# A change to a kernel

A Trainium2 kernel in raw Bass. Each change is traced through the code before it is run; then its result is given, and at the end why.

## The kernel

This version passes the check below. Parts that the changes do not touch are left out, as marked.

~~~python
import math
from contextlib import ExitStack
import concourse.bass as bass
from concourse import mybir
F32 = mybir.dt.float32
F32R = mybir.dt.float32r
I32 = mybir.dt.int32
ACT = mybir.ActivationFunctionType
ALU = mybir.AluOpType
AX = mybir.AxisListType
P = 128
EPS = 1e-5
GATE_FLOOR = 0.25
def adaln_block(nc, x, w1, w2t, b2, mask, u1, v1, u2, v2, b1_main, b1_tail, b2f, ct, wmod, out):
    NB, TOK, D = x.shape
    FB = D // P
    TT = TOK // P
    R = u1.shape[1]
    RB = R // P
    INTER = u2.shape[0]
    IB = -(-INTER // P)
    HALF = 512
    NH = D // HALF
    width = [min(P, INTER - P * i) for i in range(IB)]
    assert width[-1] == P // 2 and TOK == HALF and IB % 2 == 0 and NB % 2 == 0 and RB == 2
    REACH = 70
    def band_cols(s):
        return max(0, P * s - REACH), min(D, P * (s + 1) + REACH)
    off_band = []
    for s in range(FB):
        lo_c, hi_c = band_cols(s)
        for a, e in ((0, lo_c), (hi_c, D)):
# ... lines 33 to 38 stand in the diff
    x_tiles = x.rearrange("b (n p) d -> b n p d", p=P)
    out_tiles = out.rearrange("b (n p) d -> b n p d", p=P)
    x2_dram = nc.dram_tensor("x2_dram", [NB, TOK, D], F32, kind="Internal").ap()
    x2_tiles = x2_dram.rearrange("b (n p) d -> b n p d", p=P)
    pt_dram = nc.dram_tensor("pt_dram", [NB, P, 2, RB, TOK], F32, kind="Internal").ap()
    ga_dram = nc.dram_tensor("ga_dram", [NB, 1, D], F32, kind="Internal").ap()
    gb_dram = nc.dram_tensor("gb_dram", [NB, 1, D], F32, kind="Internal").ap()
    gbb2_dram = nc.dram_tensor("gbb2_dram", [NB, 1, D], F32, kind="Internal").ap()
    with ExitStack() as ctx:
        def sem(name):
            return ctx.enter_context(nc.semaphore(name))
        bank = ctx.enter_context(nc.psum_tensor("bank", [P, 8, HALF], F32))
        def nbytes(shape):
            return -(-math.prod(shape[1:]) * 4 // 32) * 32
        def tiles_from(at, *tiles):
            made = []
            for name, shape, *dt in tiles:
                made.append(nc.alloc_sbuf_tensor_at(name, shape, dt[0] if dt else F32, offset=at))
                at += nbytes(shape)
            return made, at
        RING = 12
        B1_AT = 1152
        LOW = B1_AT + nbytes([P, IB, 2])
        RAW_AT = LOW + 2 * nbytes([P, RB, 2 * INTER])
        PT_AT = RAW_AT + nbytes([P, TT, D])
        U2_AT = PT_AT + nbytes([P, TT, D])
        (b1_sb,), _ = tiles_from(B1_AT, ("b1_sb", [P, IB, 2]))
        (attn_hi, attn_lo), LENT_AT = tiles_from(
# ... lines 67 to 84 stand in the diff
        b2f_rows = c_pad[0:FB * NB].rearrange("p k c -> p (k c)")[:, 0:P]
        gbb2_rows = b2f_rows
        (xs0, xs2, nrm, pt_st), WM_AT = tiles_from(
# ... lines 88 to 93 stand in the diff
        (u1_lo,), _ = tiles_from(WM_AT, ("u1_lo", [P, FB, R], F32R))
        (h_hi, h_lo), RING_END = tiles_from(
            RING_AT, ("h_hi", [P, RING, TOK], F32R), ("h_lo", [P, RING, TOK], F32R))
        (w2t_sb, wm_first), _ = tiles_from(RING_AT, ("w2t_sb", [P, FB, D]), ("wm_first", [P, FB, HALF]))
        (bn1, minus_half, minus_one, eps, tick, rstd), SBUF_END = tiles_from(
            RING_END, ("bn1", [P, TT, 2, 6]), ("minus_half", [P, TT]), ("minus_one", [P, TT]),
            ("eps", [P, TT]), ("tick", [P, 1]), ("rstd", [P, NT, TT]))
        (v1_hi, v1_lo, x2t, pt, u2_hi, u2_lo, v2_hi, v2_lo, act, act_hi, act_lo, z_hi, z_lo, v2g, gb_bc,
         gbb2_bc), _ = tiles_from(
            LOW, ("v1_hi", [P, RB, 2 * INTER], F32R), ("v1_lo", [P, RB, 2 * INTER], F32R), ("x2t", [P, TT, D]),
            ("pt", [P, 2, 2, RB, TOK], F32R), ("u2_hi", [P, IB, R], F32R), ("u2_lo", [P, IB, R], F32R),
            ("v2_hi", [P, RB, D], F32R), ("v2_lo", [P, RB, D], F32R), ("act", [P, 2, TOK]),
            ("act_hi", [P, 4, TOK], F32R), ("act_lo", [P, 4, TOK], F32R), ("z_hi", [P, RB, TOK], F32R),
            ("z_lo", [P, RB, TOK], F32R), ("v2g", [P, RB, D]), ("gb_bc", [P, D]), ("gbb2_bc", [P, D]))
        (raw,), _ = tiles_from(RAW_AT, ("raw", [P, 3, RB * HALF]))
# ... lines 109 to 122 left out
        attn_hi_ready = sem("attn_hi_ready")
# ... lines 124 to 138 left out
        ga_first = sem("ga_first")
# ... lines 140 to 144 left out
        pick_made = sem("pick_made")
        beta_zeroed = sem("beta_zeroed")
        beta_mm = sem("beta_mm")
        beta_hi_ready = sem("beta_hi_ready")
        beta_lo_ready = sem("beta_lo_ready")
        beta2_mm = sem("beta2_mm")
# ... lines 151 to 156 stand in the diff
        xs_in = [[sem(f"xs_in{p}{n}") for n in range(TT)] for p in range(2)]
        x2_out = [sem(f"x2_out{n}") for n in range(TT)]
        bn1_done = sem("bn1_done")
        mv1_ready = sem("mv1_ready")
        ve_ready = sem("ve_ready")
# ... lines 162 to 166 left out
        hi_ready = sem("hi_ready")
        lo_ready = sem("lo_ready")
        y_done = sem("y_done")
# ... lines 170 to 205 left out
        GH = FB * NB // 2
# ... lines 207 to 253 left out
        for q, (a, e) in enumerate(GROUPS):
            for name, base, at in (("gate", 0, 0), ("up", INTER, UP)):
                whole = (e - a) // P * P
# ... lines 257 to 262 left out
            full, rest = (e - a) // P, (e - a) % P
# ... lines 264 to 266 left out
            if rest:
                for r in range(RB):
                    cols, rows = slice(r * P, (r + 1) * P), slice(r * rest, (r + 1) * rest)
# ... lines 270 to 276 left out
        def raw_part(slot, part):
            _, rows, blocks, n, off, _, _ = part
            if isinstance(rows, int):
                rows = slice(0, rows)
            return raw[rows, slot, off:off + blocks * n].rearrange("p (k n) -> p k n", k=blocks)
        raw_count = []
        seen = [0, 0, 0]
# ... lines 284 to 294 left out
        def _(sp):
            def tile_in_xs(t, n):
                ready, _ = source_in(t, n)
# ... lines 298 to 302 left out
            sp.dma_start(b2_sb[:], b2[:, :]).then_inc(const_in, 16)
# ... lines 304 to 309 left out
            for k in range(FB):
                rows = slice(k * P, (k + 1) * P)
                sp.dma_start(w1_sb[:, k, :], w1[rows, :]).then_inc(w_in[k], 16)
                sp.dma_start(w2t_sb[:, k, :], w2t[rows, :]).then_inc(w_in[k], 16)
# ... lines 314 to 337 left out
            for k in range(FB):
                sp.dma_start(ga_dram[:, 0, k * P:(k + 1) * P], gate_rows[k * NB:(k + 1) * NB, :]).then_inc(ga_out, 16)
            sp.wait_ge(ga_out, 16 * FB)
            def gates_a_in(b, h):
                sp.wait_ge(g_ready, (b - 1) * 8 + h * TT + TT)
                cols = slice(h * HALF, (h + 1) * HALF)
                sp.dma_start(ga_bc[:, cols], ga_dram[b, :, cols].broadcast_to([P, HALF])).then_inc(ga_in[h], 16)
# ... lines 345 to 354 left out
            def raw_load(m):
                if m >= 3:
                    sp.wait_ge(w_ready, m - 2)
                for part in pieces[m]:
                    sp.dma_start(raw_part(m % 3, part), part[0]).then_inc(raw_in[m % 3], 16)
# ... lines 360 to 391 left out
            for b in range(NB):
                if b + 3 < NB:
                    next_x2(NB + b + 3)
                if b == 0:
                    sp.wait_ge(y_done, FB * NB)
# ... lines 397 to 400 left out
                if b == 1:
                    sp.wait_ge(gb_ready, 1)
                    for k in range(FB):
                        sp.dma_start(gb_dram[:, 0, k * P:(k + 1) * P], gate_rows[k * NB:(k + 1) * NB, :]).then_inc(gb_out, 16)
# ... lines 405 to 408 left out
                if b == NB - 2:
                    sp.wait_ge(n_ready, NT * 8)
# ... lines 411 to 420 left out
            def gates_in(b):
# ... lines 422 to 424 left out
                sp.dma_start(gb_bc[:], gb_dram[b].broadcast_to([P, D])).then_inc(gb_in, 16)
                if not at_start(b):
                    sp.wait_ge(x2_biased, b * 8)
                sp.dma_start(gbb2_bc[:], gbb2_dram[b].broadcast_to([P, D])).then_inc(gbb2_in, 16)
# ... lines 429 to 458 left out
        def _(pe):
# ... lines 460 to 468 left out
            for k in range(FB):
                pe.wait_ge(w_in[k], 32)
                if k == FB - 1:
                    pe.wait_ge(flag_known, 1)
                    dense = nc.tensor.value_load(dense_flag[0:1, 0:1].bitcast(I32))
# ... lines 474 to 479 left out
            def mod_product(q):
                pe.wait_ge(wm_in[WM_PLACE[q]], 16 * len(before(q)) + 16)
                if q < 2:
                    pe.wait_ge(masked_ready, q + 1)
                elif q < 4:
                    pe.wait_ge(mod_read, q - 1)
# ... lines 486 to 492 stand in the diff
                    j = k % 4
                    last = nc.tensor.matmul(bank[32 * j:32 * j + 32, mod_bank(q), :], c_pad[:, k, :],
                                            wm_chunk(q)[:, k, :], start=(k < 4), stop=(k >= 4),
                                            skip_group_check=True)
# ... lines 497 to 500 left out
            def mod_turn(q):
                pe.wait_ge(mod_rows_ready, q + 1)
                for j in range(4):
                    cols = slice(j * P, (j + 1) * P)
                    last = nc.tensor.transpose(bank[:, mod_bank(q), cols], mod_rows[:, q % 2, cols], ident[:])
                last.then_inc(mod_turned, 1)
            def turn(t, k):
                i = t * FB + k
                if k % 4 == 0:
                    pe.wait_ge(n_ready, t * 8 + k + 4)
# ... lines 511 to 517 stand in the diff
                    last = nc.tensor.transpose(bank[:, turn_bank(i), n * P:(n + 1) * P],
                                               nrm[:, n, k * P:(k + 1) * P], ident[:])
                last.then_inc(turned, 1)
            def shift_product(v, acc, w_hi, w_lo, s, start, stop):
                nc.tensor.matmul(acc, sh_hi[:, v, s, :], w_hi, start=start, stop=False, skip_group_check=True)
                nc.tensor.matmul(acc, sh_hi[:, v, s, :], w_lo, start=False, stop=False, skip_group_check=True)
                return nc.tensor.matmul(acc, sh_lo[:, v, s, :], w_hi, start=False, stop=stop, skip_group_check=True)
            def attn_shift(s, a, e, start, stop):
                h = a // HALF
                return shift_product(0, bank[0:NB, 6 + h, a - h * HALF:e - h * HALF], attn_hi[:, s, a:e],
                                     attn_lo[:, s, a:e], s, start, stop)
            def beta_first_half():
# ... lines 530 to 533 left out
                for part in near[0][:-1]:
                    attn_shift(*part, part == near[0][0], False)
                bias_rows(0)
            def beta_product(h, whole):
                if h == 0:
                    pe.wait_ge(sh_lo_ready, 2)
                else:
                    pe.wait_ge(mod_read, 4)
                    for part in near[1][:-1]:
                        attn_shift(*part, part == near[1][0], False)
                    bias_rows(1)
                if whole:
                    if h == 0:
                        pe.wait_ge(dn_lo, len(off_band))
                    for part in far[h]:
                        attn_shift(*part, False, False)
                attn_shift(*near[h][-1], False, True).then_inc(beta_mm, 1)
            def bias_rows(h):
                for k in range(h * FB // 2, (h + 1) * FB // 2):
                    cols = slice(k % 4 * P, (k % 4 + 1) * P)
                    nc.tensor.matmul(bank[0:NB, 6 + h, cols], b2_sb[:, k:k + 1].to_broadcast([P, NB]), ident[:],
                                     start=False, stop=False, skip_group_check=True)
# ... lines 556 to 563 left out
            def beta2_turn():
                pe.wait_ge(beta2_row_ready, 1)
                for r in range(RB):
                    last = nc.tensor.transpose(bank[:, 7, R + r * NB:R + (r + 1) * NB],
                                               beta2_row[:, 0, r * P:(r + 1) * P], ident[0:NB, 0:NB])
                last.then_inc(beta2_turned, 1)
            def gate_turn(at, turned_sem):
                nc.tensor.transpose(bank[0:FB * NB, at, 0:P], gate_feat[:].rearrange("p k b -> p (k b)"),
                                    ident[:]).then_inc(turned_sem, 1)
            def first_gates_turn(h):
                pe.wait_ge(mod_placed, 5 + h)
                pe.wait_ge(beta_lo_ready, h + 1)
                nc.tensor.transpose(bank[0:GH, 6 + h, 0:P],
                                    gate_feat[:, h * FB // 2:(h + 1) * FB // 2, :].rearrange("p k b -> p (k b)"),
                                    ident[:]).then_inc(ga_turned, 1)
            def first_gates(h):
                rows = (h + 1) * GH
                pe.wait_ge(ga_rows_ready, h + 1)
                for j in range(4):
                    k = 4 * h + j
                    last = nc.tensor.matmul(bank[:, 6 + h, j * P:(j + 1) * P],
                                            ident[0:rows, k * NB:k * NB + 1].to_broadcast([rows, P]),
# ... lines 586 to 591 stand in the diff
                    pe.wait_ge(gelu_done, b * 8 + u - TT + 1)
                for part in near[h][first:last]:
                    s, a, e = part
                    if n == 0:
                        pe.wait_ge(lo_ready, b * FB + s + 1)
                        if b == 0 and h == 0:
                            pe.wait_ge(attn_lo_ready, BAND_ORDER.index(s) + 1)
                    y_part(b, u, part, part == near[h][0])
            def y_end(b, u, whole):
                n, h = u % TT, u // TT
                if whole:
                    pe.wait_ge(lo_ready, b * FB + FB)
                    if b == 0:
# ... lines 605 to 615 stand in the diff
                y_end(b, u, whole)
            def y_part(b, u, part, start):
                s, a, e = part
# ... lines 619 to 625 stand in the diff
                t = NB + b
                pe.wait_ge(lo_ready, t * FB + k + 1)
                if k == 0:
                    if b < 2:
                        pe.wait_ge(gelu_done, FB * NB - 2 + 2 * b)
                    else:
                        pe.wait_ge(pt_lo_ready, b * 2 - 2)
                slot = (t * FB + k) % RING
                for r in range(RB):
                    cols = slice(r * P, (r + 1) * P)
                    last = three(bank[:, p_bank(b, r), :], u1_hi[:, k, cols], u1_lo[:, k, cols],
                                 h_hi[:, slot, :], h_lo[:, slot, :], k == 0, k == FB - 1)
                last.then_inc(p_step, 1)
            def first_parts(at):
                for u in range(TT):
                    y_near(0, u, at, at + 1)
            def first_batch(whole):
                pe.wait_ge(masked_ready, FB)
                if whole:
                    for n, (s, a, e) in enumerate(off_band):
# ... lines 646 to 648 left out
                    pe.wait_ge(dn_masked, len(off_band))
# ... lines 650 to 671 left out
                beta_product(0, whole)
                mod_product(5)
                mod_turn(4)
                for u in range(TT):
                    y_end(0, u, whole)
                first_gates_turn(0)
                beta_product(1, whole)
                first_gates(0)
                mod_turn(5)
                y(0, 4, whole)
                first_gates_turn(1)
                y(0, 5, whole)
                first_gates(1)
# ... lines 685 to 691 stand in the diff
                q = 5 + b
                turn(b, 4)
                turn(b, 5)
                y_near(b, 0, 0, 4)
# ... lines 696 to 698 left out
                y_end(b, 0, whole)
                y(b, 1, whole)
# ... lines 701 to 703 left out
                y(b, 2, whole)
                if q < NCHUNK:
                    mod_product(q)
                y(b, 3, whole)
                turn(b + 1, 0)
                y(b, 4, whole)
# ... lines 710 to 712 left out
                y(b, 5, whole)
                turn(b + 1, 2)
                y(b, 6, whole)
# ... lines 716 to 718 left out
                y(b, 7, whole)
# ... lines 720 to 768 left out
            def z_product(b, q, j):
# ... lines 770 to 773 left out
                if at_start(b, j == 0):
                    pe.wait_ge(lo_ready, NT * FB)
# ... lines 776 to 786 left out
                else:
                    terms = ((u2_hi, act_hi), (u2_hi, act_lo), (u2_lo, act_hi))
                    for t, (weight, moving) in enumerate(terms):
                        for r in range(RB):
                            rows = slice(r * w, (r + 1) * w)
# ... lines 792 to 795 left out
            def out_product(b):
# ... lines 797 to 802 left out
                for m in range(TT * NH):
# ... lines 804 to 806 left out
                    toks, cols = slice(n * P, (n + 1) * P), slice(h * HALF, (h + 1) * HALF)
# ... lines 808 to 844 left out
        def _(ae):
            ae.wait_ge(const_in, 32)
            ae.wait_ge(zero_made, 1)
            nc.scalar.activation(c_pad[:, :, 0:NB], c_sb[:], ACT.Silu).then_inc(c_ready, 1)
            def norm(t, c, n):
# ... lines 850 to 854 left out
                nc.scalar.activation(nrm[:, n, cols], source(t)[:, n, cols], ACT.Identity, scale=rstd[:, t, n:n + 1],
                                     bias=shift[:, t, n:n + 1]).then_inc(n_ready, 1)
# ... lines 857 to 859 left out
            for n, s in enumerate(BAND_ORDER):
                a, e = band_cols(s)
                ae.wait_ge(masked_ready, n + 1)
                nc.scalar.activation(attn_hi[:, s, a:e], masked[:, s, a:e],
                                     ACT.Copy).then_inc(attn_hi_ready, 1)
            ae.wait_ge(flag_known, 1)
            dense = nc.scalar.value_load(dense_flag[0:1, 0:1].bitcast(I32))
            with nc.scalar.If(dense != 0):
                for n, (s, a, e) in enumerate(off_band):
                    ae.wait_ge(dn_masked, n + 1)
                    nc.scalar.activation(attn_hi[:, s, a:e], masked[:, s, a:e],
                                         ACT.Copy).then_inc(dn_hi, 1)
            def shift_hi(v, part):
                blocks = slice(part * FB // 2, (part + 1) * FB // 2)
                ae.wait_ge(mod_placed, (3, 9)[v] + part)
                nc.scalar.activation(sh_hi[:, v, blocks], sh[:, v, blocks], ACT.Copy).then_inc(sh_hi_ready, 1)
            def hi(t, k):
                i = t * FB + k
                if t == 0 and k == 0:
                    ae.wait_ge(mod_placed, 1)
                    ae.wait_ge(dense_past, 1)
                elif t == 0 and k == 4:
                    ae.wait_ge(mod_placed, 2)
                elif t == NB and k == 0:
                    ae.wait_ge(mod_placed, 8)
                ae.wait_ge(turned, i + 1)
                old = i - RING
                if 0 <= old < NB * FB:
                    ae.wait_ge(y_done, old // FB * 8 + 8)
                elif old >= NB * FB:
                    ae.wait_ge(p_step, old - NB * FB + 1)
                col = (SCALE1 if t < NB else SCALE2) + k
                nc.scalar.activation(h_hi[:, i % RING, :], bank[:, turn_bank(i), :], ACT.Copy,
                                     scale=table[:, t % NB, col:col + 1]).then_inc(hi_ready, 1)
            def gelu(b, u):
                ae.wait_ge(y_done, b * 8 + u + 1)
# ... lines 896 to 900 left out
            def beta_hi(h):
                ae.wait_ge(beta_mm, h + 1)
                if h == 0:
                    ae.wait_ge(beta_zeroed, 1)
                nc.scalar.activation(beta[0:NB, h * HALF:(h + 1) * HALF], bank[0:NB, 6 + h, :],
                                     ACT.Copy).then_inc(beta_hi_ready, 1)
            def first_gates(h):
# ... lines 908 to 913 stand in the diff
                nc.scalar.activation(u1_hi[:, k, :], u1_raw[:, k, :], ACT.Copy).then_inc(u1_hi_ready, 1)
            def pt_hi(b):
                ae.wait_ge(p_step, b * FB + FB)
                if b == 0:
# ... lines 918 to 921 left out
                for r in range(RB):
                    nc.scalar.activation(pt_st[:, 0, r, :], bank[:, p_bank(b, r), :], ACT.Identity,
                                         bias=table[:, b, BETA2 + r:BETA2 + r + 1]).then_inc(pt_hi_ready, 1)
            def weight_hi(m):
                if m == piece_of["u2", 0] - 1:
                    ae.wait_ge(turned, NT * FB)
# ... lines 928 to 930 left out
                for part in pieces[m]:
                    nc.scalar.activation(part[5], raw_part(m % 3, part), ACT.Copy).then_inc(w_hi_ready, 1)
            EARLY = 5
            for k in range(5):
                hi(0, k)
            shift_hi(0, 0)
            hi(0, 5)
            hi(0, 6)
            shift_hi(0, 1)
            hi(0, 7)
# ... lines 941 to 950 left out
            norm(1, 1, 0)
            norm(1, 1, 1)
            hi(1, 0)
            norm(1, 1, 2)
# ... lines 955 to 967 stand in the diff
                gelu(b, 0)
# ... lines 969 to 975 stand in the diff
                split(1)
# ... lines 977 to 982 stand in the diff
                    gelu(b, TT + k)
                    if k == 0:
                        split(3)
            for b in range(NB):
                t = NB + b
                if b == 0:
                    hi(t, 4)
                if b < NB - 1:
                    norm(t + 1, 0, 0)
                if b > 0:
                    hi(t, 4)
# ... lines 994 to 997 left out
                hi(t, 5)
                if b < NB - 1:
                    norm(t + 1, 0, 2)
                hi(t, 6)
                if b < NB - 1:
                    norm(t + 1, 0, 3)
                hi(t, 7)
                if b < NB - 1:
                    for k in range(2):
                        hi(t + 1, k)
                        norm(t + 1, 1, 2 * k)
                        norm(t + 1, 1, 2 * k + 1)
                    hi(t + 1, 2)
                    hi(t + 1, 3)
# ... lines 1012 to 1026 left out
            def act_hi_part(b, q, j):
# ... lines 1028 to 1034 left out
                nc.scalar.activation(act_hi[0:w, slot, :], act[0:w, j % 2, :], ACT.Copy).then_inc(act_hi_ready, 1)
            def v2_hi_part(b, part):
                r, cols = V2_PARTS[part]
                ae.wait_ge(v2_gated, b * 4 + part + 1)
                if part == 0 and not at_start(b):
                    ae.wait_ge(o_mm, b * 8)
                nc.scalar.activation(v2_hi[:, r, cols], v2g[:, r, cols], ACT.Copy).then_inc(v2_hi_ready, 1)
            def batch(b, q, last):
# ... lines 1043 to 1058 left out
                for r in range(RB):
                    if last and r == RB - 1:
                        ae.wait_ge(z_step, b * IB + IB)
                    nc.scalar.activation(z_hi[:, r, :], bank[:, 4 + r, :], ACT.Copy).then_inc(z_hi_ready, 1)
# ... lines 1063 to 1069 left out
        def _(dve):
            steps = [0]
            def link(ins):
                steps[0] += 1
                ins.then_inc(dve_step, 1)
                dve.wait_ge(dve_step, steps[0])
            def stats(t, n):
# ... lines 1077 to 1079 left out
                for h in range(NH):
                    nc.vector.bn_stats(bn1[:, n, h, :], source(t)[:, n, h * HALF:(h + 1) * HALF])\
                        .then_inc(bn1_done, 1)
            def aggregate(t):
                dve.wait_ge(bn1_done, t * 8 + 8)
                nc.vector.memset(tick[:], 0.0)
                for n in range(TT):
                    nc.vector.bn_aggr(mv[:, t, n, :], bn1[:, n, :, :].rearrange("p h s -> p (h s)"))\
                        .then_inc(mv1_ready, 1)
            def add(b, u):
                n, cols = u % TT, slice(u // TT * HALF, (u // TT + 1) * HALF)
                dve.wait_ge(g_ready, b * 8 + u + 1)
                nc.vector.tensor_tensor(xs[b % 3][:, n, cols], g[:, n, :], xs[b % 3][:, n, cols],
                                        ALU.add).then_inc(x2_dve, 1)
            for n in range(TT):
                stats(0, n)
            aggregate(0)
            for n, (s, a, e) in enumerate(off_band):
# ... lines 1098 to 1103 stand in the diff
                                        ALU.mult).then_inc(ready, 1)
            def attn_rest(s, a, e, ready):
                nc.vector.tensor_tensor(attn_lo[:, s, a:e], masked[:, s, a:e], attn_hi[:, s, a:e],
                                        ALU.subtract).then_inc(ready, 1)
            def band_rest(n):
                dve.wait_ge(attn_hi_ready, n + 1)
# ... lines 1110 to 1115 left out
            for n, s in enumerate(BAND_ORDER):
# ... lines 1117 to 1123 left out
            dense = nc.vector.value_load(dense_flag[0:1, 0:1].bitcast(I32))
            with nc.vector.If(dense != 0):
                for n, (s, a, e) in enumerate(off_band):
# ... lines 1127 to 1131 left out
            def clamp_gate(dst):
                v = mod_sum[:]
                nc.vector.tensor_scalar(gate_sign[:], v, 0.0, 2.0, ALU.is_ge, ALU.mult)
                link(nc.vector.scalar_tensor_tensor(gate_size[:], v, -1.0, v, ALU.mult, ALU.max))
                link(nc.vector.tensor_scalar(gate_big[:], gate_size[:], GATE_FLOOR, None, ALU.max))
                return nc.vector.scalar_tensor_tensor(dst, gate_sign[:], -1.0, gate_big[:], ALU.add, ALU.mult)
            def mod_place(q):
# ... lines 1139 to 1143 left out
                nc.vector.tensor_reduce(mod_sum[:], parts, AX.X, ALU.add).then_inc(mod_read, 1)
# ... lines 1145 to 1157 left out
            def shift_lo(v, part):
                blocks = slice(part * FB // 2, (part + 1) * FB // 2)
                dve.wait_ge(sh_hi_ready, 2 * v + part + 1)
                nc.vector.tensor_tensor(sh_lo[:, v, blocks], sh[:, v, blocks], sh_hi[:, v, blocks],
                                        ALU.subtract).then_inc(sh_lo_ready, 1)
            def beta_lo(h):
                dve.wait_ge(beta_hi_ready, h + 1)
                cols = slice(h * HALF, (h + 1) * HALF)
                nc.vector.tensor_tensor(beta[BETA_LO:BETA_LO + NB, cols], bank[0:NB, 6 + h, :], beta[0:NB, cols],
                                        ALU.subtract).then_inc(beta_lo_ready, 1)
# ... lines 1168 to 1180 left out
            def lo(t, k):
                i = t * FB + k
                dve.wait_ge(hi_ready, i + 1)
                col = (SCALE1 if t < NB else SCALE2) + k
# ... lines 1185 to 1187 left out
            def pt_lo(b):
                for r in range(RB):
                    dve.wait_ge(pt_hi_ready, b * 2 + 1 + r)
                    nc.vector.scalar_tensor_tensor(pt_st[:, 1, r, :], bank[:, p_bank(b, r), :],
                                                   table[:, b, BETA2 + r:BETA2 + r + 1], pt_st[:, 0, r, :],
                                                   ALU.add, ALU.subtract).then_inc(pt_lo_ready, 1)
# ... lines 1194 to 1244 left out
            for b in range(1, NB):
# ... lines 1246 to 1257 left out
                elif b == NB - 1:
                    dve.wait_ge(ga_out, 16 * FB)
                    dve.wait_ge(gb_turned, 1)
                    nc.vector.tensor_copy(gate_rows[:], bank[0:FB * NB, 7, 0:P]).then_inc(gb_ready, 1)
# ... lines 1262 to 1279 left out
            nc.vector.tensor_tensor(gbb2_rows, gate_rows[:], b2f_rows, ALU.mult).then_inc(gbb2_ready, 1)
# ... lines 1281 to 1308 left out
            def multiply(b, q, j):
# ... lines 1310 to 1318 left out
                nc.vector.scalar_tensor_tensor(act[0:w, j % 2, :], up, b1_sb[0:w, i, 1:2],
                                               act[0:w, j % 2, :], ALU.add, ALU.mult).then_inc(act_done, 1)
# ... lines 1321 to 1329 left out
            def batch(b, q, last):
# ... lines 1331 to 1340 left out
                for m in range(TT * NH):
# ... lines 1342 to 1345 left out
                    if last and m == TT * NH - 1:
                        for c in range(0, HALF, HALF // 2):
                            piece = x2t[:, n, h * HALF + c:h * HALF + c + HALF // 2]
                            nc.vector.tensor_tensor(piece, bank[:, 6 + m % 2, c:c + HALF // 2], piece,
                                                    ALU.add).then_inc(out_ready, 1)
                    else:
                        nc.vector.tensor_tensor(half, bank[:, 6 + m % 2, :], half, ALU.add).then_inc(out_ready, 1)
# ... lines 1353 to 1365 left out
        def _(pool):
            nc.gpsimd.memset(c_pad[:], 0.0).then_inc(zero_made, 1)
            nc.gpsimd.memset(ident[:], 0.0).then_inc(zero_made, 1)
            nc.gpsimd.memset(minus_half[:], -0.5).then_inc(zero_made, 1)
            nc.gpsimd.memset(eps[:], EPS).then_inc(zero_made, 1)
            nc.gpsimd.memset(pick_raw[:], 0.0).then_inc(zero_made, 1)
            nc.gpsimd.memset(minus_one[:], -1.0).then_inc(zero_made, 1)
            pool.wait_ge(zero_made, 6)
            nc.gpsimd.affine_select(out=ident[:], in_=ident[:], compare_op=ALU.not_equal, fill=1.0, base=0,
                                    pattern=[[-1, P]], channel_multiplier=1).then_inc(consts_made, 1)
            def rstd_and_shift(t):
                pool.wait_ge(mv1_ready, t * 4 + 4)
                nc.gpsimd.tensor_tensor(shift[:, t, :], mv[:, t, :, 0], minus_one[:], ALU.mult).then_inc(minus_ready, 1)
                nc.gpsimd.tensor_tensor(rstd[:, t, :], mv[:, t, :, 1], eps[:], ALU.add).then_inc(ve_ready, 1)
# ... lines 1380 to 1383 left out
                nc.gpsimd.tensor_tensor(shift[:, t, :], shift[:, t, :], rstd[:, t, :],
                                        ALU.mult).then_inc(shift_ready, 1)
            def gated(b, u):
                n, h = u % TT, u // TT
                cols = slice(h * HALF, (h + 1) * HALF)
                pool.wait_ge(gelu_done, b * 8 + u + 1)
                if n == 0:
                    if b == 0:
                        pool.wait_ge(ga_first, h + 1)
                    else:
                        pool.wait_ge(ga_in[h], b * 16)
                nc.gpsimd.tensor_tensor(g[:, n, :], g[:, n, :], ga_bc[:, cols], ALU.mult).then_inc(g_ready, 1)
                if not on_vector(b, u):
                    pool.wait_ge(g_ready, b * 8 + u + 1)
# ... lines 1398 to 1416 stand in the diff
                for n, part in enumerate(pieces[m]):
                    pool.wait_ge(w_hi_ready, sum(len(p) for p in pieces[:m]) + n + 1)
                    if not isinstance(part[1], int) and part[1].start:
                        pool.wait_ge(w_ready, m)
                        pool.wait_ge(half_lo_ready, n)
                    last = nc.gpsimd.tensor_tensor(part[6], raw_part(m % 3, part), part[5], ALU.subtract)
# ... lines 1423 to 1434 left out
            for t in range(NB + 2, NT):
# ... lines 1436 to 1438 left out
            def gate_v2(b):
                pool.wait_ge(v2_in, b * 16 + 16)
                pool.wait_ge(gb_in, b * 16 + 16)
                for part, (r, cols) in enumerate(V2_PARTS):
                    nc.gpsimd.tensor_tensor(v2g[:, r, cols], v2g[:, r, cols], gb_bc[:, cols],
                                            ALU.mult).then_inc(v2_gated, 1)
            def v2_lo_parts(b):
                for part, (r, cols) in enumerate(V2_PARTS):
                    pool.wait_ge(v2_hi_ready, b * 4 + part + 1)
                    nc.gpsimd.tensor_tensor(v2_lo[:, r, cols], v2g[:, r, cols], v2_hi[:, r, cols],
                                            ALU.subtract).then_inc(v2_lo_ready, 1)
            def bias_x2(b):
                pool.wait_ge(gbb2_in, b * 16 + 16)
                for m in range(TT * NH):
# ... lines 1453 to 1456 left out
                    nc.gpsimd.tensor_tensor(half, gbb2_bc[:, h * HALF:(h + 1) * HALF], half,
                                            ALU.add).then_inc(x2_biased, 1)
# ... lines 1459 to 1463 left out
def kernel(**inputs):
# ... lines 1465 to 1471 left out
    whole = inter // P * P
# ... lines 1473 to 1499 left out
~~~

## The check

Each version is built for the chip and then run in the instruction-level simulator with its race detector on. The run must end, and the outputs must be finite and agree with the reference within bounds. A version can fail by a data race, a semaphore race, a deadlock, NaN or inf, wrong values, a read of memory that it has not written, or a refusal by the build. The simulator fills memory that was never written with NaN and refuses most reads of bytes that still belong to an earlier tile. The race detector takes semaphore waits and drains, with what follows from them, as order. Queue order serves between TensorE's matmuls and transposes, except in the row-tile case below; on another engine it does not order a compute instruction's write after an earlier compute instruction's read, whatever the distance. It also counts as data races, when nothing orders them, two engines on one PSUM bank and 32-partition quadrant, reads included; two matmuls from different row tiles of one tiling mode into one bank and quadrant; and two Pool instructions in which different Q7 cores both read or both write the same 16 partitions, the cores being counted from each operand's start partition. A wait on an engine's compute instruction covers its earlier compute instructions. Most reads of SBUF or PSUM bytes last written under another tensor's name are refused, padding included.

## Change 1, to the kernel above

~~~diff
--- before.py
+++ after.py
@@ -33,6 +33,9 @@
             while a < e:
                 off_band.append((s, a, min(a + HALF, e)))
                 a = min(a + HALF, e)
+    KEPT, SPARE = 96, 32
+    CORNERS = [(FB // 2, HALF - REACH, HALF, slice(KEPT, P)), (FB // 2 - 1, HALF, HALF + REACH, slice(0, SPARE))]
+    assert REACH <= KEPT and SPARE == P - KEPT
     SCALE1, SCALE2, BETA2 = 0, FB, 2 * FB
     NCOL = 2 * FB + RB
     BETA_LO = 32
@@ -67,18 +70,18 @@
             LOW, ("attn_hi", [P, FB, D], F32R), ("attn_lo", [P, FB, D], F32R))
         (mask_sb, masked), _ = tiles_from(LOW, ("mask_sb", [P, FB, D]), ("masked", [P, FB, D]))
         off_junk = masked[:, 0, 0:HALF]
-        (xs1, g, ga_bc, beta), MISC1_AT = tiles_from(
-            LENT_AT, ("xs1", [P, TT, D]), ("g", [P, TT, HALF]), ("ga_bc", [P, D]), ("beta", [P, D], F32R))
+        (xs1, g, ga_bc, fold), MISC1_AT = tiles_from(
+            LENT_AT, ("xs1", [P, TT, D]), ("g", [P, TT, HALF]), ("ga_bc", [P, D]), ("fold", [P, NH, HALF], F32R))
         (w1_sb,), _ = tiles_from(LENT_AT, ("w1_sb", [P, FB, D]))
         (sh, sh_hi, sh_lo, off_any, off_max, dense_flag, gate_sign, gate_size), MISC1_END = tiles_from(
             MISC1_AT, ("sh", [P, 2, FB, NB]), ("sh_hi", [P, 2, FB, NB], F32R), ("sh_lo", [P, 2, FB, NB], F32R),
-            ("off_any", [P, len(off_band)]), ("off_max", [P, 1]), ("dense_flag", [P, 1]),
+            ("off_any", [P, len(off_band) + len(CORNERS)]), ("off_max", [P, 1]), ("dense_flag", [P, 1]),
             ("gate_sign", [P, 4, NB]), ("gate_size", [P, 4, NB]))
         NT = 2 * NB
-        (ident, table, c_pad, gate_rows, mod_sum, gate_big, b2_sb, pick_raw, pick, mv, shift), C_AT = tiles_from(
+        (ident, table, c_pad, gate_rows, mod_sum, gate_big, b2_sb, pick_raw, pick, both, mv, shift), C_AT = tiles_from(
             RAW_AT + 3 * nbytes([P, RB * HALF]), ("ident", [P, P]), ("table", [P, NB, NCOL]), ("c_pad", [P, FB, 32]),
             ("gate_rows", [FB * NB, P]), ("mod_sum", [P, 4, NB]), ("gate_big", [P, 4, NB]), ("b2_sb", [P, FB]),
-            ("pick_raw", [P, NB]), ("pick", [P, NB], F32R), ("mv", [P, NT, TT, 2]), ("shift", [P, NT, TT]))
+            ("pick_raw", [P, NB]), ("pick", [P, NB], F32R), ("both", [P, 2 * NB], F32R), ("mv", [P, NT, TT, 2]), ("shift", [P, NT, TT]))
         (gate_feat,), MISC2_END = tiles_from(C_AT, ("gate_feat", [P, FB, NB]))
         (c_sb,), _ = tiles_from(C_AT, ("c_sb", [P, FB, NB]))
         assert MISC1_END <= RAW_AT + 3 * nbytes([P, RB * HALF]) and MISC2_END <= PT_AT
@@ -88,6 +91,9 @@
             PT_AT, ("xs0", [P, TT, D]), ("xs2", [P, TT, D]), ("nrm", [P, TT, D]), ("pt_st", [P, 2, RB, TOK], F32R))
         xs = [xs0, xs1, xs2]
         beta2_row = pt_st[0:NB, 1].bitcast(F32)
+        PT_HALF = PT_AT + nbytes([P, 3, TT, D]) + nbytes([P, RB, TOK])
+        (beta,), _ = tiles_from(PT_HALF, ("beta", [P, D], F32R))
+        (corner,), _ = tiles_from(PT_HALF, ("corner", [P, RB, TOK], F32R))
         mod_rows = pt_st[:, 0].bitcast(F32)
         (wm_sb,), RING_AT = tiles_from(WM_AT, ("wm_sb", [P, FB, HALF]))
         (u1_raw, u1_hi), _ = tiles_from(WM_AT, ("u1_raw", [P, FB, R]), ("u1_hi", [P, FB, R], F32R))
@@ -151,6 +157,10 @@
         beta2_row_ready = sem("beta2_row_ready")
         beta2_turned = sem("beta2_turned")
         table_ready = sem("table_ready")
+        fold_made = sem("fold_made")
+        fold_turned = sem("fold_turned")
+        fold_ready = sem("fold_ready")
+        corner_ready = [sem("corner_ready0"), sem("corner_ready1")]
         u1_in = sem("u1_in")
         u1_hi_ready = sem("u1_hi_ready")
         u1_ready = sem("u1_ready")
@@ -486,7 +496,7 @@
                 elif q < 6:
                     pe.wait_ge(lo_ready, FB - 5 + q)
                 elif q == 6:
-                    pe.wait_ge(ga_first, 2)
+                    pe.wait_ge(fold_ready, 2)
                 else:
                     pe.wait_ge(mod_read, q)
                 for k in range(FB):
@@ -511,7 +521,7 @@
                 if turn_before(i) is not None:
                     pe.wait_ge(lo_ready, turn_before(i) + 1)
                 elif turn_bank(i) == 6:
-                    pe.wait_ge(ga_first, 1)
+                    pe.wait_ge(fold_ready, 1)
                 if t == 1 and k < 2:
                     pe.wait_ge(mod_read, 5 + k)
                 for n in range(TT):
@@ -586,6 +596,12 @@
                                             gate_rows[0:rows, :], start=(j == 0), stop=(j == 3),
                                             skip_group_check=True)
                 last.then_inc(ga_spread, 1)
+            def fold_turn(h):
+                pe.wait_ge(beta_lo_ready, h + 1)
+                pe.wait_ge(ga_first, h + 1)
+                rows = BETA_LO + NB
+                nc.tensor.matmul(bank[0:2 * NB, 6 + h, :], both[0:rows, :], beta[0:rows, h * HALF:(h + 1) * HALF],
+                                 start=True, stop=True).then_inc(fold_turned, 1)
             def y_near(b, u, first=0, last=None):
                 n, h = u % TT, u // TT
                 if first == 0 and b * 8 + u >= TT:
@@ -605,11 +621,25 @@
                         pe.wait_ge(dn_lo, len(off_band))
                     for part in far[h]:
                         y_part(b, u, part, False)
-                if b == 0 and n == 0:
-                    pe.wait_ge(pick_made, 3)
-                    pe.wait_ge(beta_lo_ready, h + 1)
-                nc.tensor.matmul(bank[:, n, :], pick[:, b:b + 1].to_broadcast([P, P]),
-                                 beta[:, h * HALF:(h + 1) * HALF], start=False, stop=True,
+                if b == 0:
+                    if n == 0:
+                        pe.wait_ge(pick_made, 7)
+                        pe.wait_ge(beta_lo_ready, h + 1)
+                    nc.tensor.matmul(bank[:, n, :], pick[:, b:b + 1].to_broadcast([P, P]),
+                                     beta[:, h * HALF:(h + 1) * HALF], start=False, stop=True,
+                                     skip_group_check=True).then_inc(y_done, 1)
+                    return
+                toks = slice(n * P, (n + 1) * P)
+                if whole:
+                    s, a, e, rest = CORNERS[h]
+                    nc.tensor.matmul(bank[:, n, a - h * HALF:e - h * HALF], h_hi[rest, (b * FB + s) % RING, toks],
+                                     attn_hi[rest, s, a:e], start=False, stop=False, skip_group_check=True)
+                if n == 0:
+                    pe.wait_ge(corner_ready[h], (2 + h) * b)
+                    if b == 1:
+                        pe.wait_ge(fold_made, 4)
+                        pe.wait_ge(fold_ready, h + 1)
+                nc.tensor.matmul(bank[:, n, :], corner[:, h, toks], fold[:, h, :], start=False, stop=True,
                                  skip_group_check=True).then_inc(y_done, 1)
             def y(b, u, whole):
                 y_near(b, u)
@@ -619,7 +649,10 @@
                 n, h = u % TT, u // TT
                 slot, toks = (b * FB + s) % RING, slice(n * P, (n + 1) * P)
                 acc = bank[:, n, a - h * HALF:e - h * HALF]
-                for i, (moving, weight) in enumerate(((h_hi, attn_hi), (h_hi, attn_lo), (h_lo, attn_hi))):
+                terms = [(h_hi, attn_hi), (h_hi, attn_lo), (h_lo, attn_hi)]
+                if b > 0 and part == CORNERS[h][:3]:
+                    del terms[0]
+                for i, (moving, weight) in enumerate(terms):
                     nc.tensor.matmul(acc, moving[:, slot, toks], weight[:, s, a:e], start=start and i == 0,
                                      stop=False, skip_group_check=True)
             def p_product(b, k):
@@ -685,7 +718,9 @@
                 y(0, 6, whole)
                 turn(1, 0)
                 turn(1, 1)
+                fold_turn(0)
                 y(0, 7, whole)
+                fold_turn(1)
                 turn(1, 2)
                 turn(1, 3)
             def attention(b, whole):
@@ -908,6 +943,26 @@
                 ae.wait_ge(ga_spread, h + 1)
                 nc.scalar.activation(ga_bc[:, h * HALF:(h + 1) * HALF], bank[:, 6 + h, :],
                                      ACT.Copy).then_inc(ga_first, 1)
+            def fold_rows(h):
+                ae.wait_ge(fold_turned, h + 1)
+                ae.wait_ge(fold_made, 4)
+                rows = slice(KEPT, KEPT + 2 * NB) if h == 0 else slice(0, 2 * NB)
+                nc.scalar.activation(fold[rows, h, :], bank[0:2 * NB, 6 + h, :], ACT.Copy).then_inc(fold_ready, 1)
+            def corner_pick(b, h):
+                ae.wait_ge(y_done, (b - 1) * 8 + (h + 1) * TT)
+                if b == 1:
+                    ae.wait_ge(fold_turned, h + 1)
+                    ae.wait_ge(pick_made, 7)
+                rows = CORNERS[h][3]
+                nc.scalar.activation(corner[rows, h, :], pick[rows, b:b + 1].to_broadcast([SPARE, TOK]),
+                                     ACT.Copy).then_inc(corner_ready[h], 1)
+            def corner_rows(b, h):
+                i = b * FB + CORNERS[h][0]
+                ae.wait_ge(hi_ready, i + 1)
+                ae.wait_ge(y_done, (b - 1) * 8 + (h + 1) * TT)
+                for rows in ((slice(0, KEPT),), (slice(SPARE, 2 * SPARE), slice(2 * SPARE, P)))[h]:
+                    nc.scalar.activation(corner[rows, h, :], h_hi[rows, i % RING, :],
+                                         ACT.Copy).then_inc(corner_ready[h], 1)
             def u1_part(c):
                 k = slice(2 * c, 2 * c + 2)
                 ae.wait_ge(u1_in, 16)
@@ -955,13 +1010,18 @@
             hi(1, 1)
             norm(1, 1, 3)
             gelu(0, 6)
+            fold_rows(0)
             hi(1, 2)
             hi(1, 3)
+            fold_rows(1)
+            corner_pick(1, 0)
             gelu(0, 7)
             for b in range(1, NB):
                 hi(b, 4)
-                for k in range(5, FB):
-                    hi(b, k)
+                hi(b, 5)
+                corner_rows(b, 0)
+                hi(b, 6)
+                hi(b, 7)
                 if b == 5:
                     shift_hi(1, 0)
                     shift_hi(1, 1)
@@ -969,7 +1029,9 @@
                 split = (lambda c: u1_part(c)) if b == NB - 1 else (lambda c: None)
                 norm(b + 1, 0, 0)
                 split(0)
+                corner_pick(b, 1)
                 gelu(b, 1)
+                corner_rows(b, 1)
                 norm(b + 1, 0, 1)
                 norm(b + 1, 0, 2)
                 gelu(b, 2)
@@ -977,6 +1039,8 @@
                 norm(b + 1, 0, 3)
                 gelu(b, 3)
                 split(2)
+                if b < NB - 1:
+                    corner_pick(b + 1, 0)
                 for k in range(4):
                     hi(b + 1, k)
                     norm(b + 1, 1, k)
@@ -1098,6 +1162,11 @@
                 dve.wait_ge(mask_in[2 * s // FB], 16)
                 link(nc.vector.tensor_scalar(off_junk[:, 0:e - a], mask_sb[:, s, a:e], 0.0, 0.0, ALU.not_equal,
                                              ALU.max, accum_out=off_any[:, n:n + 1]))
+            link(nc.vector.memset(off_any[:, len(off_band):], 0.0))
+            for n, (s, a, e, rest) in enumerate(CORNERS):
+                col = len(off_band) + n
+                link(nc.vector.tensor_scalar(off_junk[rest, 0:e - a], mask_sb[rest, s, a:e], 0.0, 0.0, ALU.not_equal,
+                                             ALU.max, accum_out=off_any[rest, col:col + 1]))
             nc.vector.tensor_reduce(off_max[:], off_any[:], AX.X, ALU.max).then_inc(off_known, 1)
             def mask_product(src_bank, s, a, e, ready):
                 nc.vector.tensor_tensor(masked[:, s, a:e], bank[:, src_bank, 0:e - a], mask_sb[:, s, a:e],
@@ -1398,19 +1467,33 @@
                     nc.gpsimd.tensor_tensor(xs[b % 3][:, n, cols], g[:, n, :], xs[b % 3][:, n, cols],
                                             ALU.add).then_inc(x2_pool, 1)
             pool.wait_ge(consts_made, 1)
-            nc.gpsimd.tensor_copy(pick_raw[0:NB, :], ident[0:NB, 0:NB]).then_inc(pick_made, 1)
-            pool.wait_ge(pick_made, 1)
+            for at in (0, KEPT):
+                rows = slice(at, at + 2 * NB)
+                nc.gpsimd.tensor_tensor(pick_raw[rows, :], ident[rows, at:at + NB], ident[rows, at + NB:at + 2 * NB],
+                                        ALU.add).then_inc(pick_made, 1)
             nc.gpsimd.tensor_copy(pick_raw[BETA_LO:BETA_LO + NB, :],
                                   ident[BETA_LO:BETA_LO + NB, BETA_LO:BETA_LO + NB]).then_inc(pick_made, 1)
-            pool.wait_ge(pick_made, 2)
+            pool.wait_ge(pick_made, 3)
+            nc.gpsimd.memset(both[:].bitcast(F32), 0.0).then_inc(pick_made, 1)
+            pool.wait_ge(pick_made, 4)
+            nc.gpsimd.tensor_copy(both[0:NB, :], ident[0:NB, 0:2 * NB]).then_inc(pick_made, 1)
+            nc.gpsimd.tensor_copy(both[BETA_LO:BETA_LO + NB, :],
+                                  ident[BETA_LO:BETA_LO + NB, BETA_LO - NB:BETA_LO + NB]).then_inc(pick_made, 1)
             nc.gpsimd.tensor_copy(pick[:], pick_raw[:]).then_inc(pick_made, 1)
+            nc.gpsimd.memset(beta[:].bitcast(F32), 0.0).then_inc(beta_zeroed, 1)
             rstd_and_shift(0)
             pool.wait_ge(off_known, 1)
             nc.gpsimd.partition_all_reduce(dense_flag[:], off_max[:], P, bass.bass_isa.ReduceOp.max)\
                 .then_inc(flag_known, 1)
             pool.wait_ge(dense_past, 1)
             pool.wait_ge(attn_mm, FB)
-            nc.gpsimd.memset(beta[:].bitcast(F32), 0.0).then_inc(beta_zeroed, 1)
+            nc.gpsimd.memset(fold[:].bitcast(F32), 0.0).then_inc(fold_made, 1)
+            pool.wait_ge(fold_made, 1)
+            pool.wait_ge(attn_hi_ready, FB)
+            for h, rows in ((0, slice(0, KEPT)), (1, slice(SPARE, 2 * SPARE)), (1, slice(2 * SPARE, P))):
+                s, a, e, _ = CORNERS[h]
+                nc.gpsimd.tensor_copy(fold[rows, h, a - h * HALF:e - h * HALF],
+                                      attn_hi[rows, s, a:e]).then_inc(fold_made, 1)
             def weight_lo(m):
                 if m == piece_of["u2", 2] - 1:
                     pool.wait_ge(pt_out, 16 * NB)
~~~

### Trace

1. The hunks, in order.
- Constants `KEPT, SPARE = 96, 32` and `CORNERS`.
- `fold` takes `beta`'s old place; `off_any` grows by 2 columns; `both` is new.
- `beta` and `corner` are both placed at `PT_HALF`.
- New semaphores `fold_made`, `fold_turned`, `fold_ready`, `corner_ready[0..1]`.
- `mod_product(6)` and `turn` on bank 6 now wait on `fold_ready` instead of `ga_first`.
- `fold_turn(h)`: a matmul into `bank[0:2*NB, 6+h]`.
- `y_end`: for b > 0 the closing matmul is `corner` × `fold`; one extra matmul when `whole`.
- `y_part` drops the hi×hi term of the corner part for b > 0.
- `fold_turn(0)`, `fold_turn(1)` placed around `y(0, 7)`.
- ScalarE: `fold_rows`, `corner_pick`, `corner_rows` and their calls.
- VectorE: two more mask tests into `off_any`.
- Pool: `pick_raw`, `both`, an earlier `beta` memset, `fold` memset and copies.

2. Sizes. `b * 8 + u` and `FB * NB` counts give FB = 8, TT = 4, D = 1024, NH = 2. `b == 5`, `c_pad[0:FB * NB]` and an even NB fit NB = 8, which is used below; the input shapes are left out. CORNERS[0] = (4, 442, 512, 96:128) and CORNERS[1] = (3, 512, 582, 0:32). `band_cols(4)` starts at 512 − 70 = 442 and `band_cols(3)` ends at 582, so both agree.

3. Addresses. `nbytes([P, TT, D])` = 16384, three of them 49152, so `pt_st` starts at PT_AT + 49152. It holds 2·2·512·4 = 8192 bytes, 4096 per half. `PT_HALF` = PT_AT + 49152 + 4096, which is `pt_st[:, 1]`. `beta` ([P, 1024]) and `corner` ([P, 2, 512]) are 4096 bytes each and fit exactly. Columns `h*512:(h+1)*512` of `beta` are the bytes of `corner[:, h]`. `mod_rows` is `pt_st[:, 0]` and is untouched. Three names now share the second half: `beta`, `corner`, `pt_st`.

4. Pool `pick_made`: two adds (1, 2), copy (3), memset (4), two copies (5, 6), `pick` (7). Readers wait for 7. The `pick` copy reads `pick_raw` after `pool.wait_ge(pick_made, 3)`. The `both` copies follow the wait for 4 and write rows 0:8 and 32:40, each with input and output starting at the same partition. `fold_turn` comes after `pe.wait_ge(pick_made, 7)` in `y_end(0, 0)`, which covers `both`.

5. Values of `both` and `pick`. `both[p, c]` = 1 at c = p for p < 8; on rows 32..39, `ident[p, 24 + c]` gives c = p − 24 = 8..15. So `fold_turn` puts beta hi in rows 0..7 and beta lo in rows 8..15. `pick[p, b]` = 1 at p = b, 8+b, 32+b, 96+b, 104+b. For b = 0 the extra rows meet zeroed rows of `beta`, so the sum is unchanged. For h = 0, `fold[96:112]` holds hi and lo and `pick` rows 96+b, 104+b select them; for h = 1 rows b and 8+b do. The arithmetic agrees.

6. `fold_made`: memset 1, three copies 2..4; Pool waits for 1 before the copies, and the waits on TensorE and ScalarE are for 4. The memset keeps the waits `dense_past` and `attn_mm` that guarded those bytes. The `beta` memset moves before them, into `pt_st[:, 1]`, which no printed line uses that early.

7. Banks 6 and 7. `fold_turn(h)` waits `ga_first >= h+1`, so ScalarE has emptied the bank. `fold_rows(h)` waits `fold_turned`. The next TensorE writers wait `fold_ready` 1 and 2, which imply the old `ga_first` waits.

8. `corner[:, 0]` over `beta` half 0. The last readers are `y_end(0, 0..3)` and `fold_turn(0)`. `corner_pick(1, 0)` waits `y_done >= 4` and `fold_turned >= 1`. For h = 1 the waits are `y_done >= 8` and `fold_turned >= 2`. `corner_rows(1, h)` follows on ScalarE behind those waits. Rows 0:96 plus 96:128, and 0:32 plus 32:64 plus 64:128, are all written under `corner` before the matmul reads them. Counts per batch: h = 0 gives 2, h = 1 gives 3, equal to `(2 + h) * b`. Batch b+1's writes wait `y_done >= 8b + 4(h+1)`, after batch b's reads, so no later increment can fill an earlier wait.

9. Deadlock? `corner_rows(b, 0)` needs `hi_ready >= 8b + 5`, made by the earlier `hi(b, 4)`. `y_end(b, 0)` needs it, and ScalarE issues it before `gelu(b, 0)`. `corner_pick(b, 1)` and `corner_rows(b, 1)` need `y_done >= 8b` and, between them, `gelu(b, 1)` needs 8b + 2; TensorE needs them only at u = 4. `fold_rows(0)` follows `gelu(0, 6)`, whose `y_done >= 7` is made before `fold_turn(0)`. `fold_rows(1)` follows `hi(1, 3)`, needing `turn(1, 3)`; `turn_bank` is left out, and the printed `fold_ready >= 2` wait is only in `mod_product(6)`, later. No cycle shows.

10. Ring reuse. `corner_rows(b, h)` reads slot `i % 12`; b = 1 gives slots 0 and 11. The overwrite `hi` at i + 12 waits `y_done >= 8b + 8`; that TensorE increment follows the waits on `corner_ready[h]`, so the ScalarE read is ordered through semaphores.

11. The third name. `pt_lo(0)` writes `pt_st[:, 1]` after `p_step`, which TensorE makes after every `y_end`. `beta2_row = pt_st[0:NB, 1]` is the other user: `beta2_turn` reads `beta2_row[:, 0, r*P:(r+1)*P]`, the bytes of `corner[0:8, 0, 0:256]`. Its inputs come from `shift_hi(1, ·)`, issued at b == 5. If the row were written in batches 5 to 7, before the last h = 0 matmul, it would collide with `corner_rows(b, 0)`. Its writer and the call of `beta2_turn` are left out. It also needs `u1_hi`, split only at `b == NB - 1`, which points to a time after the last h = 0 matmul; the printed lines show no overlap.

12. The new mask tests. They read `mask_sb[96:128, 4, 442:512]` and `mask_sb[0:32, 3, 512:582]`, after the loop's `mask_in` waits, each linked; the memset fills both new columns first. Output and accumulator start at the input's partition. Does the band leave these rows empty? Rows 608..639 against columns up to 511 are at least 97 apart, beyond REACH 70; rows 384..415 against 512 likewise. The flag stays 0.

13. The `whole` branch is still built. Its matmul uses 32 rows at partition 96 or 0 into bank n, between full-row matmuls, which is another tiling mode than its neighbours. Consecutive ones of one half h go to banks n and n+1. It does not run with the flag at 0. Partition starts 0, 32, 64, 96 match the tile positions that the Trainium skill, TensorE: Matmul & The Clock Gate, allows.

14. The dropped term requires `b > 0` and `part == CORNERS[h][:3]`; if that part is first in `near[h]`, `start` moves to the next term through `i == 0`, which still holds. `near` is left out. `fold` rows copy `attn_hi` at columns 442:512 and 0:70, zero elsewhere, so the term returns once.

15. ScalarE `fold_rows(0)` reads PSUM partitions 0:16 and writes 96:112; `beta_lo` already shifts 0 to 32 on VectorE, and the Trainium skill does not say ScalarE refuses it. Space: 64 and 32 more bytes under the asserts, whose total cannot be formed.

16. No printed line shows a fault. The riskiest new access is `corner` over `beta` and `beta2_row`; the first is closed by `ae.wait_ge(fold_turned, h + 1)` with the `y_done` wait, the second rests on the late `u1_part`. A race or a read under another name there is the possible failure; the version is expected to pass.

Verdict before the run: it passes the check (chance of passing: 62 in 100).

### Result

The version failed with a data race.

~~~text
RaceCondition: Serialization hazard (Pool instruction with Q7 core 0 reading SBUF partitions 32-47 then Pool instruction with Q7 core 2 reading SBUF partitions 32-47): the earlier instruction is Pool instruction #18 and engine Pool is only synchronized with Pool instructions through #16 when the current instruction issues; two Q7 cores both reading, or both writing, the same 16 SBUF partitions at the same time can corrupt data and hang the Pool engine (seen on trn2 hardware). Make the Pool engine wait for the earlier instruction's completion before it issues the current one.
Earlier instruction:
I-16046 :  PL TensorCopy out=[dt.float32r@both_76_set+512:[[16, 8], [1, 16]]] in=[dt.float32@ident_67_set+4120:[[128, 8], [1, 16]]]  update:S[pick_made]++1
Current instruction:
I-16047 :  PL TensorCopy out=[dt.float32r@pick_75_set:[[8, 128], [1, 8]]] in=[dt.float32@pick_raw_74_set:[[8, 128], [1, 8]]]  update:S[pick_made]++1
~~~

## Trying a fix

The message says that Pool instruction #18, the copy into `both[BETA_LO:BETA_LO + NB, :]`, and the following copy into `pick` both read partitions 32-47 on different cores. Cores are counted from the operand's start: #18 starts at 32, so core 0 has 32-47; the `pick` copy starts at 0, so core 2 has them. The change put the two `both` copies after `pool.wait_ge(pick_made, 4)`, with no wait before `pick`. Counts 5 and 6 must arrive first, so a wait for 6 is needed.

The `fold` copies repeat the slip. Rows 0:96 give 32-47 to core 2 and 64-79 to core 4; the copies from 32 and 64 give each to core 0. Those two need count 2, and the next Pool work needs count 4.

~~~diff
--- before.py
+++ after.py
@@ -1480,4 +1480,5 @@
             nc.gpsimd.tensor_copy(both[BETA_LO:BETA_LO + NB, :],
                                   ident[BETA_LO:BETA_LO + NB, BETA_LO - NB:BETA_LO + NB]).then_inc(pick_made, 1)
+            pool.wait_ge(pick_made, 6)
             nc.gpsimd.tensor_copy(pick[:], pick_raw[:]).then_inc(pick_made, 1)
             nc.gpsimd.memset(beta[:].bitcast(F32), 0.0).then_inc(beta_zeroed, 1)
@@ -1493,6 +1494,8 @@
             for h, rows in ((0, slice(0, KEPT)), (1, slice(SPARE, 2 * SPARE)), (1, slice(2 * SPARE, P))):
                 s, a, e, _ = CORNERS[h]
+                pool.wait_ge(fold_made, h + 1)
                 nc.gpsimd.tensor_copy(fold[rows, h, a - h * HALF:e - h * HALF],
                                       attn_hi[rows, s, a:e]).then_inc(fold_made, 1)
+            pool.wait_ge(fold_made, 4)
             def weight_lo(m):
                 if m == piece_of["u2", 2] - 1:
~~~

The waits count only earlier Pool instructions, so they cannot deadlock, and no count changes. The second and third `fold` copies both wait for 2 and touch disjoint partitions, 32-63 and 64-127; the third increment comes after the first of those waits. The wait for 4 covers whatever Pool work follows. The remaining risk is a fault hidden behind the first: the left-out writer of `beta2_row` beside `corner`, or `turn_bank`. Both look likely to be ordered. Chance of passing: 77 in 100.

The patched version passed the check.

The run confirms that both hunks together pass in the simulator, not on a chip. The patch cures the fault and keeps the whole change. It gives up the overlap of the `pick` copy with the `both` copies, and of the second and third `fold` copies with the first; the third may still overlap the second. The `fold` waits were not tested alone. "The next Pool work needs count 4" rests on left-out lines: the call that follows the loop is not printed.

## Why change 1 failed

The check states the rule that decides the case: two Pool instructions in which different Q7 cores both read, or both write, the same 16 partitions count as a data race when nothing orders them. In the passing kernel `pool.wait_ge(pick_made, 2)` stood between the partition-32 copy and the `pick` copy. The Trainium skill, GPSIMD Engine Reference, states that consecutive Pool instructions are no barrier between cores.

The trace in hindsight. Step 4 fell short by an omission. It noted that the `both` copies have "input and output starting at the same partition" and that the `pick` copy "reads `pick_raw` after `pool.wait_ge(pick_made, 3)`". Both statements are true. The step checked waits for data dependences only, and it never compared start partitions between neighbours. The diff prints a copy starting at 32 directly before a 128-partition copy, with no wait between the two.

Step 6 counted `fold_made` but skipped the same test on the three `fold` copies, which start at 0, 32 and 64 with no wait between them. Step 16's "No printed line shows a fault" is therefore false.

Three smaller statements are also false, without bearing on the result. Step 3 says that three names share the second half of `pt_st`, but the tiles placed from `LOW`, `v1_hi` first, run on without a gap past the end of `pt_st`, so at least one of them lies on those bytes too. Step 9 says that the printed `fold_ready >= 2` wait is only in `mod_product(6)`, but `y_end(1, 4)` also has it, through `pe.wait_ge(fold_ready, h + 1)`; that too comes after `turn(1, 3)`, so no cycle follows. Step 15 counts 32 more bytes for `off_any`, but with D = 1024 `off_band` has 20 entries, and `nbytes` rounds both 20 and 22 columns to 96 bytes, so `off_any` takes no more space.

The risk ranked first, `corner` over `beta` and `beta2_row`, is unchanged in the patched version, and the simulator raised nothing there.

To carry over. When a change touches Pool instructions or their waits, map each pair that no wait orders, neighbours or not, to Q7 cores, counting from each operand's start partition. The race detector refuses a pair in which different cores both read, or both write, the same 16 partitions, even in different tensors.
